# A change to a kernel

A Trainium2 kernel in Tile for eight cores. Each change is traced through the code before it is run; then its result is given, and at the end why.

## The inputs

From the reference program:

~~~python
kernel_name = 'mk_recurrent_d1_jaxref_r4_b1900b'
~~~

The reference program's inputs, by name, type and shape, before any split over the cores:

~~~text
L0_attn_x: bfloat16 [8, 1024, 256]
L0_attn_Wq: bfloat16 [256, 256]
L0_attn_Wk: bfloat16 [256, 256]
L0_attn_Wv: bfloat16 [256, 256]
L0_attn_Wo: bfloat16 [256, 256]
L0_attn_Wa: bfloat16 [256, 16]
L0_attn_ba: bfloat16 [16]
L0_attn_Wb: bfloat16 [256, 16]
L0_attn_bb: bfloat16 [16]
L0_attn_Wgd: bfloat16 [256, 128]
L0_attn_Wgu: bfloat16 [128, 256]
L0_attn_rms_w: bfloat16 [16, 16]
L0_attn_qcw: bfloat16 [256, 4]
L0_attn_qcb: bfloat16 [256]
L0_attn_kcw: bfloat16 [256, 4]
L0_attn_kcb: bfloat16 [256]
L0_attn_vcw: bfloat16 [256, 4]
L0_attn_vcb: bfloat16 [256]
L0_ffn_gate_w: bfloat16 [256, 8]
L0_ffn_w1: bfloat16 [8, 256, 512]
L0_ffn_b1: bfloat16 [8, 512]
L0_ffn_ln1_g: bfloat16 [8, 512]
L0_ffn_ln1_b: bfloat16 [8, 512]
L0_ffn_w2: bfloat16 [8, 512, 256]
L0_ffn_b2: bfloat16 [8, 256]
L0_ffn_ln_g: bfloat16 [256]
L0_ffn_ln_b: bfloat16 [256]
~~~

## The kernel

This version passes the check below. Parts that the changes do not touch are left out, as marked.

~~~python
import numpy as np
import concourse.bass as bass
import concourse.tile as tile
from concourse import mybir
from concourse.mybir import ActivationFunctionType as AF, AluOpType as ALU
F32 = mybir.dt.float32
BF = mybir.dt.bfloat16
U16 = mybir.dt.uint16
I32 = mybir.dt.int32
U32 = mybir.dt.uint32
AX = mybir.AxisListType
def input_shard_spec():
    return {"L0_attn_x": (("core_a", "core_b", "hbm"), None, None)}
def _consts():
    import ml_dtypes
    p = np.arange(128)
    c, t = p // 32, p % 32
    same = c[:, None] == c[None, :]
    tri_incl = (same & (t[:, None] <= t[None, :])).astype(np.float32)
    tri_excl = (same & (t[:, None] < t[None, :])).astype(np.float32)
    ind = (c[:, None] == np.arange(4)[None, :]).astype(np.float32)
    rep = lambda v: np.broadcast_to(np.asarray(v, np.float32)[None, :], (128, len(v)))
# ... lines 23 to 29 stand in the diff
    p64 = p % 64
    eye64 = (p64[:, None] == q[None, :]).astype(np.float32)
    eye32 = (t[:, None] == np.arange(32)[None, :]).astype(np.float32)
    samec = p64[:, None] // 32 == q[None, :] // 32
    strict = (samec & (p64[:, None] < q[None, :])).astype(np.float32)
    incl = (samec & (p64[:, None] <= q[None, :])).astype(np.float32)
    bfc = np.concatenate([ident, tri128, eye64, eye32, strict, strict, incl, incl], axis=1).astype(ml_dtypes.bfloat16)
    P2, Q2 = p64[:, None], q[None, :]
    masks = [(P2 // 2 == Q2 // 2) & (P2 % 2 == 0) & (Q2 % 2 == 1)]
    for m in (2, 4, 8):
        masks.append((P2 // (2 * m) == Q2 // (2 * m)) & ((P2 // m) % 2 == 1) & ((Q2 // m) % 2 == 0))
    mk = np.stack(masks, axis=1).astype(np.uint16).reshape(128, 4 * 64)
    return f32c, bfc, mk
def kernel(tc, ins, outs):
    from contextlib import ExitStack
# ... lines 45 to 53 left out
    xdr = xd.rearrange("(n p) d -> p n d", p=128)
    P = {k[3:]: v[tuple(slice(None) for _ in v.shape)] for k, v in ins.items()}
    es = ExitStack()
    with es:
        sb = es.enter_context(tc.sbuf_pool(name="sb", bufs=1))
        eps_ = ExitStack()
# ... lines 60 to 68 stand in the diff
            return ps.tile([128, 1024], BF, name=name, tag="bank")
        def ibank(name="ibank"):
# ... lines 71 to 80 stand in the diff
            xh = wk.tile([128, n], F32, name=f"rsx{n}{tag}")
            u = wk.tile([128, n], F32, name=f"rsu{n}{tag}")
            e.tensor_scalar(y[:].bitcast(I32), x.bitcast(I32), -0.5, float(0x5F3759DF), op0=ALU.mult, op1=ALU.add)
            e.tensor_scalar(xh[:], x, -0.5, None, op0=ALU.mult)
            for it in range(iters):
                e.tensor_tensor(u[:], y[:], y[:], op=ALU.mult)
                e.tensor_tensor(u[:], u[:], xh[:], op=ALU.mult)
                e.scalar_tensor_tensor(out if it == iters - 1 else y[:], u[:], 1.5, y[:], op0=ALU.add, op1=ALU.mult)
# ... lines 89 to 95 left out
        for n, c in enumerate(("qcw", "kcw", "vcw")):
            nc.scalar.dma_start(out=cw[:, 2 * n:2 * n + 2, :], in_=P["attn_" + c].rearrange("(k p) t -> p k t", p=128))
        nc.sync.dma_start(out=xt[:, 4:8], in_=xr[:, 4:8])
        gw = sb.tile([128, 2, 8], BF, name="gw")
        nc.scalar.dma_start(out=gw[:], in_=P["ffn_gate_w"].rearrange("(k p) f -> p k f", p=128))
        Wab = sb.tile([128, 2, 32], BF, name="Wab")
        nc.sync.dma_start(out=Wab[:, :, 0:16], in_=P["attn_Wa"].rearrange("(k p) f -> p k f", p=128))
# ... lines 103 to 109 stand in the diff
        nc.sync.dma_start(out=brow[:, 784:800], in_=P["attn_bb"].unsqueeze(0))
        for n, c in enumerate(("qcb", "kcb", "vcb")):
            nc.sync.dma_start(out=brow[:, n * 256:(n + 1) * 256], in_=P["attn_" + c].unsqueeze(0))
        mk = sb.tile([128, 4, 64], U16, name="mk")
        nc.sync.dma_start(out=mk[:], in_=mk_d.rearrange("p (l c) -> p l c", l=4))
        zero = ea.tile([128, 256], BF, name="zero")
        nc.vector.memset(zero[:], 0.0)
        nc.sync.dma_start(out=xdr, in_=zero[:, 0:256].unsqueeze(1).broadcast_to([128, 23, 256]))
# ... lines 118 to 138 left out
        ident, tri128, eye64, eye32 = bfc[:, 0:128], bfc[:, 128:256], bfc[:, 256:320], bfc[:, 320:352]
        LPmask = bfc[:, 352:608]
        rowlo, rowhi, par = f32c[:, 299:300], f32c[:, 300:301], (f32c[:, 301:302], f32c[:, 302:303])
        pairm = f32c[:, 303:335]
        ones = sb.tile([128, 128], BF, name="ones")
        nc.vector.memset(ones[:], 1.0)
        xnT = ea.tile([128, 2, 1027], BF, name="xnT")
# ... lines 146 to 151 stand in the diff
        vr = sb.tile([128, 8], F32, name="vr")
        xn = sb.tile([128, 8, 256], BF, name="xn")
        xT = ea.tile([128, 2, 1024], BF, name="xT")
        for hh in range(2):
            for i in range(4 * hh, 4 * hh + 4):
# ... lines 157 to 162 left out
            for i in range(4 * hh, 4 * hh + 4):
                nc.vector.tensor_scalar(xn[:, i], xt[:, i], mv[:, i, 0:1], rstd[:, i:i + 1], op0=ALU.subtract, op1=ALU.mult)
        for hh in range(2):
            b = bankbf()
            for k in range(2):
                for i in range(4):
# ... lines 169 to 175 stand in the diff
            nc.scalar.copy(out=xT[:, :, hh * 512:hh * 512 + 512], in_=b[:].rearrange("p (k n) -> p k n", k=2))
        bab = bank("bab")
        for i in range(8):
            o = bab[:, i * 32:(i + 1) * 32]
            nc.tensor.matmul(o, ones[0:1, :], brow[0:1, 768:800], start=True, stop=False)
# ... lines 181 to 184 left out
        nc.scalar.activation(sabf, bab[:, 0:256], AF.Exp, scale=-1.0)
# ... lines 186 to 191 left out
        la = sb.tile([128, 8, 16], F32, name="la")
        nc.scalar.activation(la[:], al[:], AF.Ln)
        bg = bank("bg")
        laf = la[:].rearrange("p i h -> p (i h)")
        nc.tensor.matmul(bg[:, 0:128], f32c[:, 0:128], laf, start=True, stop=True)
        nc.tensor.matmul(bg[:, 128:256], f32c[:, 128:256], laf, start=True, stop=True)
        ein = sb.tile([128, 2, 128], F32, name="ein")
        eng = sb.tile([128, 128], F32, name="eng")
        G = sb.tile([128, 16, 4], F32, name="G")
        nc.scalar.activation(ein[:].rearrange("p a b -> p (a b)"), bg[:, 0:256], AF.Exp)
# ... lines 202 to 214 stand in the diff
        nc.vector.tensor_tensor(beg[:], be[:], eng[:].rearrange("p (i h) -> p i h", h=16), op=ALU.mult)
        Wf = ea.tile([128, 4, 2, 768], BF, name="Wf")
        for t in range(4):
            cwb = wk.tile([128, 768], BF, name="cwb")
            for hh in range(2):
                b = ibank()
                for n in range(3):
                    nc.tensor.matmul(b[:, n * 128:(n + 1) * 128], cw[:, 3 * hh + n, t:t + 1].broadcast_to([128, 128]), ident, start=True, stop=True)
# ... lines 223 to 229 stand in the diff
        for k in range(2):
            nc.tensor.matmul(blg[:, 64:72], ones[:], gw[:, k], start=k == 0, stop=k == 1)
        sg = sb.tile([128, 8], F32, name="sg")
        nc.vector.tensor_copy(sg[:], blg[:, 64:72])
        lg = sb.tile([128, 8, 8], F32, name="lg")
        nc.vector.tensor_tensor(lg[:], mv[:, :, 0:1].broadcast_to([128, 8, 8]), sg[:].unsqueeze(1).broadcast_to([128, 8, 8]), op=ALU.mult)
        nc.vector.tensor_tensor(lg[:], blg[:, 0:64].rearrange("p (i e) -> p i e", e=8), lg[:], op=ALU.subtract)
        nc.vector.tensor_tensor(lg[:], lg[:], rstd[:].unsqueeze(2).broadcast_to([128, 8, 8]), op=ALU.mult)
# ... lines 238 to 246 left out
        for s_ in range(2):
            nc.vector.tensor_tensor(mask[s_][:], ixf[:, :, s_:s_ + 1].broadcast_to([128, 8, 8]), iota8.unsqueeze(1).broadcast_to([128, 8, 8]), op=ALU.is_equal)
        sel = sb.tile([128, 8, 8], BF, name="sel")
        nc.vector.tensor_tensor(sel[:], mask[0][:], mask[1][:], op=ALU.add)
        selv = sel[:].rearrange("p i e -> p (i e)")
        bpos = hbank("bpos")
# ... lines 253 to 259 stand in the diff
        nc.vector.tensor_tensor(gt[:], bcnt[:, 0:8].unsqueeze(2).broadcast_to([128, 8, 8]), f32c[:, 268:276].unsqueeze(1).broadcast_to([128, 8, 8]), op=ALU.is_gt)
        nt_ = sb.tile([128, 8], F32, name="nt_")
        nc.vector.tensor_reduce(nt_[:], gt[:], axis=AX.X, op=ALU.add)
        en = sb.tile([128, 3, 8], F32, name="en")
        prev = nt_[:]
        for q, sh in enumerate((1, 2, 4)):
# ... lines 266 to 269 left out
        nc.vector.tensor_tensor(base[:], prev, nt_[:], op=ALU.subtract)
        nc.vector.tensor_scalar(base[:], base[:], 128.0, None, op0=ALU.mult)
        slot = sb.tile([128, 8, 8], F32, name="slot")
        nc.vector.tensor_tensor(slot[:], bpos[:, 0:64].rearrange("p (i e) -> p i e", e=8), base[:].unsqueeze(1).broadcast_to([128, 8, 8]), op=ALU.add)
        slot_f = sb.tile([128, 2, 8], F32, name="slot_f")
        for s_ in range(2):
            nc.vector.tensor_tensor(mask[s_][:], mask[s_][:], slot[:], op=ALU.mult)
            nc.vector.tensor_reduce(slot_f[:, s_], mask[s_][:], axis=AX.X, op=ALU.add)
# ... lines 278 to 280 left out
        nc.vector.tensor_tensor(le[:], prev.unsqueeze(1).broadcast_to([128, 23, 8]), f32c[:, 276:299].unsqueeze(2).broadcast_to([128, 23, 8]), op=ALU.is_le)
        ejf = sb.tile([128, 24], F32, name="ejf")
        nc.vector.tensor_reduce(ejf[:, 0:23], le[:], axis=AX.X, op=ALU.add)
# ... lines 284 to 286 left out
        ohj = sb.tile([128, 24], BF, name="ohj")
        nc.vector.tensor_scalar(ohj[:, 0:23], ejf[:, 0:23], f32c[:, 335:336], None, op0=ALU.is_equal)
        for i in range(8):
            for s_ in range(2):
                sc = nc.gpsimd.indirect_dma_start(out=xd, out_offset=bass.IndirectOffsetOnAxis(ap=slot_i[:, s_, i:i + 1].bitcast(U32), axis=0), in_=xn[:, i], in_offset=None)
# ... lines 292 to 300 stand in the diff
        for f in range(4):
            nc.tensor.transpose(bt[:, f * 16:(f + 1) * 16], lgb[:, f * 128:(f + 1) * 128], ident[0:16, 0:16])
        lgT = sb.tile([128, 2, 8, 4], F32, name="lgT")
        nc.vector.tensor_copy(lgT[:].rearrange("p g e f -> p (g e) f"), bt[:, 0:64].rearrange("p (f n) -> p n f", f=4))
        lgTf = lgT[:].rearrange("p g e f -> p (g e f)")
        ss = sb.tile([128, 8, 32], F32, name="ss")
        rn = sb.tile([128, 8, 32], F32, name="rn")
        qk, VK, UW = [None] * 8, [None] * 8, [None] * 8
        sgd = sb.tile([128, 1024], BF, name="sgd")
        LP = [None] * 8
        X = [None] * 8
        def proj(q):
            for i in (2 * q, 2 * q + 1):
                b1 = bank()
                b2 = bank()
                qk[i] = wk.tile([128, 512], BF, name="qk", bufs=8)
                VK[i] = wk.tile([128, 2, 256], BF, name="VK", bufs=8)
                for (b, lo, n) in ((b1, 0, 512), (b2, 512, 256)):
                    nc.tensor.matmul(b[:, 0:n], ones[0:1, :], brow[0:1, lo:lo + n], start=True, stop=False)
                    for t in range(4):
                        for k in range(2):
# ... lines 322 to 329 stand in the diff
                b = bank()
                for k in range(2):
                    nc.tensor.matmul(b[:], Wgd[:, k], xnT[:, k, 3 + hh * 512:3 + hh * 512 + 512], start=k == 0, stop=k == 1)
                nc.scalar.activation(sgd[:, hh * 512:(hh + 1) * 512], b[:], AF.Silu)
        def front(q):
            g2 = slice(2 * q, 2 * q + 2)
            ssf, rnf = ss[:, g2].rearrange("p i h -> p (i h)"), rn[:, g2].rearrange("p i h -> p (i h)")
            nc.vector.tensor_scalar(ssf, ssf, 1e-12, None, op0=ALU.max)
            rsqrt(rnf, ssf, 64)
            sQ = wk.tile([128, 2, 16], F32, name="sQ")
            sK1 = wk.tile([128, 2, 16], F32, name="sK1")
            sK2 = wk.tile([128, 2, 16], F32, name="sK2")
            nc.vector.tensor_tensor(sQ[:], rn[:, g2, 0:16], eiv[:, 0, g2], op=ALU.mult)
            nc.vector.scalar_tensor_tensor(sK1[:], rn[:, g2, 16:32], -1.0, eiv[:, 1, g2], op0=ALU.mult, op1=ALU.mult)
            nc.vector.tensor_tensor(sK2[:], rn[:, g2, 16:32], beg[:, g2], op=ALU.mult)
# ... lines 345 to 351 stand in the diff
                for hf in range(2):
                    nc.tensor.transpose(b[:, (hf * 2) * 128:(hf * 2 + 1) * 128], VK[i][:, 1, hf * 128:(hf + 1) * 128], ident)
                    nc.tensor.transpose(b[:, (hf * 2 + 1) * 128:(hf * 2 + 2) * 128], qk[i][:, hf * 128:(hf + 1) * 128], ident)
                    nc.tensor.transpose(b[:, (4 + hf) * 128:(5 + hf) * 128], qk[i][:, 256 + hf * 128:384 + hf * 128], ident)
                TQ = wk.tile([128, 4, 2, 128], BF, name="TQ")
                TK = wk.tile([128, 2, 128], BF, name="TK")
                nc.vector.tensor_copy(TK[:].rearrange("p a n -> p (a n)"), b[:, 512:768])
# ... lines 359 to 366 stand in the diff
                        hf, a, rr = n // 4, (n // 2) % 2, n % 2
                        a = a ^ rr
                        r = r2 * 2 + rr
# ... lines 370 to 375 stand in the diff
                    xo = XT[i][:, rh * 8:rh * 8 + 8].rearrange("p (a h) c -> p a h c", h=2)[:, :, :, 1::2]
                    lo = LP[i][:, 2 * rh:2 * rh + 2].rearrange("p r f (k h c) -> p (r f) k h c", k=2, h=2)[:, :, 0, :, 1::2]
                    nc.vector.copy_predicated(xo, mk[:, 0, 1::2].unsqueeze(1).unsqueeze(1).broadcast_to([128, 4, 2, 32]), lo)
        def hd(e):
            r, hf, hp = e // 4, (e // 2) % 2, e % 2
            return r, hf, hp, hf * 8 + r * 2 + hp
        A2 = (slice(0, 64), slice(64, 128))
        NM = [None] * 16
        MT = [None] * 16
# ... lines 385 to 395 stand in the diff
            def pt(i, e):
                r, hf, hp, h = hd(e)
                return LP[i][:, r, hf, 128 + hp * 64:192 + hp * 64]
            def prod(rh, lh, rhs):
                b = ibank()
                for e8 in range(8):
# ... lines 402 to 407 stand in the diff
                return ap.rearrange("p j (b s m) -> p j b s m", s=2, m=m)[:, :, :, s, :]
            def first(lv, i, rh):
                m = 2 << lv
                mm = half(mk[:, lv + 1].unsqueeze(1).broadcast_to([128, 8, 64]), 0, m)
                R = RI[lv][cnt[lv] % 3]
                cnt[lv] += 1
                b = prod(rh, lambda e: nl(i, e), lambda e: X[i][:, e])
                nc.vector.copy_predicated(half(R[:], 0, m), mm, half(b, 0, m))
                return R
            def second(lv, i, rh, R):
                m = 2 << lv
                es8 = slice(rh * 8, rh * 8 + 8)
                b3 = prod(rh, lambda e: R[:, e - rh * 8], lambda e: XT[i][:, e])
                if m < 8:
                    b2 = prod(rh, lambda e: XT[i][:, e], lambda e: R[:, e - rh * 8])
                    nc.scalar.copy(out=half(X[i][:, es8], 0, m), in_=half(b2, 0, m))
                nc.scalar.copy(out=half(XT[i][:, es8], 1, m), in_=half(b3, 1, m))
# ... lines 425 to 437 stand in the diff
                    h = hd(e)[3]
                    for pa in A2:
                        o = b[pa].rearrange("p (k n) -> p k n", k=2)[:, :, h * 16:h * 16 + 16] if km else b[pa, h * 32:h * 32 + 32]
                        nc.tensor.matmul(o, lh(e)[pa], rhs(h)[pa], start=True, stop=True)
                return b
            vk = {i: VK[i][:].rearrange("p k (h d) -> p h k d", d=16) for i in (2 * q, 2 * q + 1)}
            Z, Y = {}, {}
            for i in vk:
# ... lines 446 to 458 stand in the diff
                for tl in range(2):
                    i = 2 * q + tl
                    for hf in range(2):
                        for r in range(4):
                            h0 = hf * 8 + r * 2
                            co = (tl * 2 + hf) * 64
                            nc.tensor.matmul(b[32 * r:32 * r + 32, co:co + 64], qk[i][pc, 256 + h0 * 16:288 + h0 * 16], UW[i][pc, h0:h0 + 2].rearrange("p h k d -> p k h d"), start=True, stop=True)
                nm = NM[q * 4 + c] = wk.tile([128, 2, 4, 32], BF, name="NM", bufs=8)
                gb = G[:, 4 * q:4 * q + 4, c].unsqueeze(2).broadcast_to([128, 4, 32])
                Gm = wk.tile([128, 4, 32], F32, name="Gm")
                GI = wk.tile([128, 4, 32], F32, name="GI")
                nc.gpsimd.tensor_tensor(Gm[:], gb, pairm.unsqueeze(1).broadcast_to([128, 4, 32]), op=ALU.mult)
                nc.gpsimd.tensor_tensor(GI[:], gb, eye32.unsqueeze(1).broadcast_to([128, 4, 32]), op=ALU.mult)
                gv = Gm[:].unsqueeze(2).broadcast_to([128, 4, 2, 32])
                nc.vector.tensor_tensor(nm[:].rearrange("p k a n -> p a k n"), b[:, 0:256].rearrange("p (a k n) -> p a k n", k=2, n=32), gv, op=ALU.mult)
                tm = wk.tile([128, 128], BF, name="tm", bufs=4)
# ... lines 475 to 480 stand in the diff
                qe = wk.tile([128, 256], BF, name="qe")
                nc.vector.tensor_tensor(qe[:].rearrange("p (h d) -> p h d", d=16), bv[:, :, 1], qk[i][:, 0:256].rearrange("p (h d) -> p h d", d=16), op=ALU.add)
                nc.scalar.copy(out=PU[i][:], in_=bv[:, :, 0])
                bt = bankbf()
# ... lines 485 to 490 stand in the diff
            for k in range(8 * q, min(8 * q + 8, 31)):
                i, c = k // 4, k % 4
                tl = i % 2
                b = bank()
                mt, nm = MT[q * 4 + c], NM[q * 4 + c]
                for hf in range(2):
                    for r in range(4):
# ... lines 498 to 503 stand in the diff
            for r in range(4):
                b = bank()
                pr = slice(32 * r, 32 * r + 32)
                for tl in range(2):
                    i = q * 2 + tl
                    for hf in range(2):
                        for c in range(4):
                            nc.tensor.matmul(b[32 * c:32 * c + 32, (tl * 2 + hf) * 32:(tl * 2 + hf) * 32 + 32], QE[i][pr, hf, 32 * c:32 * c + 32], S[i * 4 + c][pr, hf, :], start=True, stop=True)
# ... lines 512 to 517 stand in the diff
            so = wk.tile([128, 32], F32, name="so")
            nc.vector.tensor_reduce(so[:], sq[:].rearrange("p (h d) -> p h d", d=16), axis=AX.X, op=ALU.add)
            nc.vector.tensor_scalar(so[:], so[:], 1.0 / 16, 1e-6, op0=ALU.mult, op1=ALU.add)
            rsqrt(so[:], so[:], 32)
            og = wk.tile([128, 512], BF, name="og", bufs=1)
# ... lines 523 to 528 stand in the diff
                    nc.tensor.transpose(bt[:, (tl * 2 + k) * 128:(tl * 2 + k + 1) * 128], og2[:, tl * 256 + k * 128:tl * 256 + (k + 1) * 128], ident)
            oT = wk.tile([128, 512], BF, name="oT", bufs=1)
            nc.scalar.copy(out=oT[:], in_=bt[:, 0:512])
            by = bank()
            for tl in range(2):
                i = 2 * q + tl
                for k in range(2):
                    nc.tensor.matmul(by[:, tl * 256:(tl + 1) * 256], oT[:, (tl * 2 + k) * 128:(tl * 2 + k + 1) * 128], Wo2[:, k], start=k == 0, stop=k == 1)
                tmp = wk.tile([128, 256], BF, name="tmp", bufs=1)
# ... lines 538 to 549 stand in the diff
        eps_.close()
        lt = es.enter_context(tc.sbuf_pool(name="lt", bufs=1, reuse_waits="tile"))
        lngb = lt.tile([128, 2, 256], BF, name="lngb")
        nc.sync.dma_start(out=lngb[:, 0], in_=P["ffn_ln_g"].partition_broadcast(128))
        nc.sync.dma_start(out=lngb[:, 1], in_=P["ffn_ln_b"].partition_broadcast(128))
        res = lt.tile([128, 8, 256], BF, name="res")
        tg = [lt.tile([128, 2, 256], BF, name=f"tg{q}") for q in range(4)]
        for q in range(4):
# ... lines 558 to 561 left out
            nc.scalar.activation(tg[q][:].rearrange("p a f -> p (a f)"), b[:], AF.Tanh, scale=0.5)
        gf = []
        ejr = {}
        def ffn_h(j):
            if j % 2 == 0:
# ... lines 567 to 573 stand in the diff
                        if j == a == k == 0:
# ... lines 575 to 581 stand in the diff
            ea_ = nc.scalar.value_load(ej[0:1, j:j + 1], min_val=0, max_val=7)
            b = hbank()
            nc.tensor.matmul(b[:], ohj[:, j:j + 1].broadcast_to([128, 128]), b12[:, 0:512], start=True, stop=False)
            for k in range(2):
                nc.tensor.matmul(b[:], xgT[:, xo + k * 128:xo + (k + 1) * 128], w1f[:, bass.ds(e * 1024 + k * 512, 512)], start=False, stop=k == 1)
# ... lines 587 to 610 stand in the diff
            nc.scalar.copy(out=yg[:, j % 2], in_=by[:, 0:256])
            if j % 2 == 1 or j == 22:
                nt = j % 2 + 1
# ... lines 614 to 624 stand in the diff
            c1 = sb.tile([128, 8], F32, name="c1")
            c2 = sb.tile([128, 8], F32, name="c2")
            nc.scalar.activation(c1[:], dl[:], AF.Tanh, scale=0.5)
            nc.vector.tensor_scalar(c2[:], c1[:], -0.5, 0.5, op0=ALU.mult, op1=ALU.add)
            nc.vector.tensor_scalar(c1[:], c1[:], 0.5, 0.5, op0=ALU.mult, op1=ALU.add)
            y12 = lt.tile([128, 2, 8, 256], BF, name="y12")
            for i in range(8):
                for s_ in range(2):
                    nc.gpsimd.indirect_dma_start(out=y12[:, s_, i], out_offset=None, in_=yd, in_offset=bass.IndirectOffsetOnAxis(ap=slot_i[:, s_, i:i + 1].bitcast(U32), axis=0))
            gf[:] = [lt.tile([128, 256], BF, name=f"gf{i}") for i in range(8)]
# ... lines 635 to 641 stand in the diff
                nc.vector.bn_stats(hs[:], acc[:, i])
                nc.vector.bn_aggr(am[:, i], hs[:])
# ... lines 644 to 649 stand in the diff
                nc.vector.tensor_tensor(z[:], z[:], lngb[:, 1], op=ALU.add)
                th = wk.tile([128, 256], BF, name="th")
                nc.scalar.activation(th[:], z[:], AF.Tanh, scale=0.5)
# ... lines 653 to 679 stand in the diff
    tile_mesh_allgather_device(tc, all_d[:, :, :].flatten(), mine_d[:, :].flatten(), replica_groups=[list(range(8))])
    for r in range(8):
        (nc.sync, nc.scalar)[r % 2].dma_start(out=outs[0][r], in_=all_d[r])
~~~

## The check

Each version is built for the chip and then run in the instruction-level simulator with its race detector on. The run must end, and the outputs must be finite and agree with the reference within bounds. A version can fail by a data race, a semaphore race, a deadlock, NaN or inf, wrong values, a read of memory that it has not written, or a refusal by the build. The simulator fills memory that was never written with NaN and refuses most reads of bytes that still belong to an earlier tile. Tile gives a tile its slot at its first write; tiles of one tag take their slots in the order in which the code first writes them, while other ready work may be reordered; a deadlock over slots is found when the kernel is built. The race detector takes semaphore waits and drains, with what follows from them, as order. Queue order serves between TensorE's matmuls and transposes, except in the row-tile case below; on another engine it does not order a compute instruction's write after an earlier compute instruction's read, whatever the distance. It also counts as data races, when nothing orders them, two engines on one PSUM bank and 32-partition quadrant, reads included; two matmuls from different row tiles of one tiling mode into one bank and quadrant; and two Pool instructions in which different Q7 cores both read or both write the same 16 partitions, the cores being counted from each operand's start partition. A wait on an engine's compute instruction covers its earlier compute instructions. Most reads of SBUF or PSUM bytes last written under another tensor's name are refused, padding included.

## Change 1, to the kernel above

~~~diff
--- before.py
+++ after.py
@@ -23,7 +23,7 @@
     par = (p // 16) % 2
     pair = (par[:, None] == (np.arange(32) // 16)[None, :]).astype(np.float32)
     cols = np.stack([t < 16, t >= 16, par == 0, par == 1], axis=1).astype(np.float32)
-    f32c = np.concatenate([tri_incl, tri_excl, ind, rep(np.arange(8)), rep(128 * np.arange(8)), rep(np.arange(23)), cols, pair, p[:, None].astype(np.float32)], axis=1)
+    f32c = np.concatenate([tri_incl, tri_excl, ind, rep(np.arange(8)), rep(128 * np.arange(8)), rep(np.arange(23)), cols, pair, p[:, None].astype(np.float32), (p[:, None] == (p // 16)[None, :]).astype(np.float32)], axis=1)
     ident = np.eye(128, dtype=np.float32)
     tri128 = (p[:, None] < p[None, :]).astype(np.float32)
     q = np.arange(64)
@@ -60,9 +60,9 @@
         wk = es.enter_context(tc.sbuf_pool(name="wk", bufs=2))
         ea = eps_.enter_context(tc.sbuf_pool(name="ea", bufs=1))
         ps = es.enter_context(tc.psum_pool(name="ps", bufs=2))
-        ips = es.enter_context(tc.psum_pool(name="ips", bufs=3))
+        ips = es.enter_context(tc.psum_pool(name="ips", bufs=4))
         fps = es.enter_context(tc.psum_pool(name="fps", bufs=1))
-        hps = es.enter_context(tc.psum_pool(name="hps", bufs=2))
+        hps = es.enter_context(tc.psum_pool(name="hps", bufs=1))
         def bank(name="bank"):
             return ps.tile([128, 512], F32, name=name, tag="bank")
         def bankbf(name="bankbf"):
@@ -71,10 +71,12 @@
             return ips.tile([128, 512], F32, name=name, tag="ibank")
         def hbank(name="hbank"):
             return hps.tile([128, 512], F32, name=name, tag="hbank")
-        def fbank(name="fbank"):
-            return fps.tile([128, 512], F32, name=name, tag="fbank")
-        def fbankbf(name="fbankbf"):
-            return fps.tile([128, 1024], BF, name=name, tag="fbank")
+        fb = fps.tile([128, 512], F32, name="fb")
+        zt_v, y_v = fb[:, 0:256].bitcast(BF), fb[:, 256:512]
+        def ztbank():
+            return zt_v
+        def ybank():
+            return y_v
         def rsqrt(out, x, n, tag="", iters=2):
             e = nc.vector
             y = wk.tile([128, n], F32, name=f"rsy{n}{tag}")
@@ -103,7 +105,7 @@
         nc.sync.dma_start(out=Wab[:, :, 16:32], in_=P["attn_Wb"].rearrange("(k p) f -> p k f", p=128))
         for n, w in enumerate(("Wq", "Wk", "Wv")):
             nc.sync.dma_start(out=Wq[:, :, n * 256:(n + 1) * 256], in_=P["attn_" + w].rearrange("(k p) f -> p k f", p=128))
-        f32c = sb.tile([128, 336], F32, name="f32c")
+        f32c = sb.tile([128, 464], F32, name="f32c")
         nc.sync.dma_start(out=f32c[:], in_=f32c_d)
         brow = ea.tile([1, 800], BF, name="brow")
         nc.sync.dma_start(out=brow[:, 768:784], in_=P["attn_ba"].unsqueeze(0))
@@ -146,6 +148,14 @@
         nc.gpsimd.memset(xnT[:, :, 0:3], 0.0)
         XT = [None] * 8
         RI = [[sb.tile([128, 8, 64], BF, name=f"RI{l}{b}") for b in range(3)] for l in range(3)]
+        def xt_preset(i):
+            XT[i] = wk.tile([128, 16, 64], BF, name="XT", bufs=4)
+            nc.gpsimd.tensor_copy(XT[i][:], eye64.unsqueeze(1).broadcast_to([128, 16, 64]))
+        for i in range(4):
+            xt_preset(i)
+        for l in range(3):
+            for b_ in range(3):
+                nc.gpsimd.tensor_copy(RI[l][b_][:], eye64.unsqueeze(1).broadcast_to([128, 8, 64]))
         st = sb.tile([128, 8, 6], F32, name="st")
         mv = sb.tile([128, 8, 2], F32, name="mv")
         rstd = sb.tile([128, 8], F32, name="rstd")
@@ -169,7 +179,7 @@
                     nc.tensor.transpose(b[:, (k * 4 + i) * 128:(k * 4 + i + 1) * 128], xn[:, hh * 4 + i, k * 128:(k + 1) * 128], ident)
             nc.vector.tensor_copy(xnT[:, :, 3 + hh * 512:3 + hh * 512 + 512], b[:].rearrange("p (k n) -> p k n", k=2))
         for hh in range(2):
-            b = fbankbf()
+            b = ips.tile([128, 1024], BF, name="xTb", tag="ibank")
             for k in range(2):
                 for i in range(4):
                     nc.tensor.transpose(b[:, (k * 4 + i) * 128:(k * 4 + i + 1) * 128], xt[:, hh * 4 + i, k * 128:(k + 1) * 128], ident)
@@ -202,13 +212,13 @@
         nc.scalar.activation(eng[:], bg[:, 0:128], AF.Exp, scale=-1.0)
         bgc = hbank("bgc")
         for i in range(8):
-            if i % 2 == 0:
-                lab2 = wk.tile([128, 2, 16, 16], F32, name="lab", tag="X", bufs=3)
-                nc.gpsimd.tensor_copy(lab2[:].rearrange("p a h d -> p (a h) d"), la[:, i:i + 2].rearrange("p a h -> p (a h)").unsqueeze(2).broadcast_to([128, 32, 16]))
-            lab = lab2[:, i % 2]
             for hf in range(2):
                 c0 = (i * 2 + hf) * 4
-                nc.tensor.matmul(bgc[:, c0:c0 + 4], lab[:, hf * 8:hf * 8 + 8, :].rearrange("p h d -> p (h d)"), f32c[:, 256:260], start=True, stop=True)
+                nc.tensor.matmul(bgc[0:8, c0:c0 + 4], la[:, i, hf * 8:hf * 8 + 8], f32c[:, 256:260], start=True, stop=True)
+        csum = sb.tile([8, 64], F32, name="csum")
+        nc.vector.tensor_copy(csum[:], bgc[0:8, 0:64])
+        bgc = ips.tile([128, 512], F32, name="bgc2", tag="ibank")
+        nc.tensor.matmul(bgc[:, 0:64], f32c[0:8, 336:464], csum[:], start=True, stop=True)
         nc.scalar.activation(G[:].rearrange("p a c -> p (a c)"), bgc[:, 0:64], AF.Exp)
         eiv = ein[:].rearrange("p a (i h) -> p a i h", h=16)
         beg = sb.tile([128, 8, 16], F32, name="beg")
@@ -223,7 +233,7 @@
                 nc.scalar.copy(out=cwb[:, hh * 384:(hh + 1) * 384], in_=b[:, 0:384])
             for k in range(2):
                 (nc.vector, nc.gpsimd)[t // 3].tensor_tensor(Wf[:, t, k], Wq[:, k], cwb[:], op=ALU.mult)
-        blg = fbank("blg")
+        blg = ybank()
         for i in range(8):
             for k in range(2):
                 nc.tensor.matmul(blg[:, i * 8:(i + 1) * 8], xT[:, k, i * 128:(i + 1) * 128], gw[:, k], start=k == 0, stop=k == 1)
@@ -253,7 +263,7 @@
         nc.tensor.matmul(bpos[:, 0:64], tri128, selv, start=True, stop=False)
         for i in range(7):
             nc.tensor.matmul(bpos[:, (i + 1) * 8:64], ones[:], sel[:, i].unsqueeze(1).broadcast_to([128, 7 - i, 8]), start=False, stop=i == 6)
-        bcnt = hbank("bcnt")
+        bcnt = ybank()
         for i in range(8):
             nc.tensor.matmul(bcnt[:, 0:8], ones[:], sel[:, i], start=i == 0, stop=i == 7)
         gt = sb.tile([128, 8, 8], F32, name="gt")
@@ -292,9 +302,6 @@
                 tc.declare_no_dep(sc.ins, group="scatter", reason="rows are distinct")
                 tc.add_to_no_dep_group("scatter", sc.ins)
         xdr = xd.rearrange("(n p) d -> p n d", p=128)
-        for l in range(3):
-            for b_ in range(3):
-                nc.gpsimd.tensor_copy(RI[l][b_][:], eye64.unsqueeze(1).broadcast_to([128, 8, 64]))
         Wo2 = sb.tile([128, 2, 256], BF, name="Wo2")
         rwf = sb.tile([128, 2], F32, name="rwf")
         bt = hps.tile([128, 1024], BF, name="btg", tag="hbank")
@@ -322,8 +329,8 @@
                             nc.tensor.matmul(b[:, 0:n], xnT[:, k, i * 128 + t:i * 128 + t + 128], Wf[:, t, k, lo:lo + n], start=False, stop=(t == 3 and k == 1))
                 nc.scalar.activation(qk[i][:], b1[:], AF.Silu)
                 nc.scalar.activation(VK[i][:, 0], b2[:, 0:256], AF.Silu)
-                sq = wk.tile([128, 512], BF, name="sq", bufs=1)
-                nc.gpsimd.tensor_tensor(sq[:], qk[i][:], qk[i][:], op=ALU.mult)
+                sq = wk.tile([128, 512], BF, name="sq")
+                nc.scalar.activation(sq[:], qk[i][:], AF.Square)
                 nc.vector.tensor_reduce(ss[:, i], sq[:].rearrange("p (h d) -> p h d", d=16), axis=AX.X, op=ALU.add)
             if q % 2 == 1:
                 hh = q // 2
@@ -345,7 +352,7 @@
             for i in (2 * q, 2 * q + 1):
                 z3 = lambda ap: ap.rearrange("p (h d) -> p h d", d=16)
                 bc = lambda s_: s_[:, i - 2 * q].unsqueeze(2).broadcast_to([128, 16, 16])
-                nc.gpsimd.tensor_tensor(z3(qk[i][:, 0:256]), z3(qk[i][:, 0:256]), bc(sQ), op=ALU.mult)
+                (nc.vector if q == 0 else nc.gpsimd).tensor_tensor(z3(qk[i][:, 0:256]), z3(qk[i][:, 0:256]), bc(sQ), op=ALU.mult)
                 nc.vector.tensor_tensor(z3(VK[i][:, 1]), z3(qk[i][:, 256:512]), bc(sK1), op=ALU.mult)
                 nc.vector.tensor_tensor(z3(qk[i][:, 256:512]), z3(qk[i][:, 256:512]), bc(sK2), op=ALU.mult)
                 b = bankbf()
@@ -359,8 +366,8 @@
                 for hp in range(2):
                     nc.scalar.activation(TQ[:, :, hp, :], b[:, 0:512].rearrange("p (a n) -> p a n", a=4), AF.Copy, scale=par[hp])
                 LP[i] = wk.tile([128, 4, 2, 256], BF, name="LP", bufs=4)
-                XT[i] = wk.tile([128, 16, 64], BF, name="XT", bufs=4)
-                nc.gpsimd.tensor_copy(XT[i][:], eye64.unsqueeze(1).broadcast_to([128, 16, 64]))
+                if XT[i] is None:
+                    xt_preset(i)
                 for r2 in range(2):
                     bs = [bank(), bank()]
                     for n in range(8):
@@ -370,6 +377,7 @@
                         pr = slice(32 * r, 32 * r + 32)
                         pa = slice(64 * a, 64 * a + 64)
                         nc.tensor.matmul(bs[rr][pa, hf * 256:(hf + 1) * 256], TK[pr, hf, pa], TQ[pr, 2 * hf:2 * hf + 2, :, pa], start=True, stop=True)
+                    yield
                     for rr in range(2):
                         nc.vector.tensor_tensor(LP[i][:, r2 * 2 + rr], bs[rr][:].rearrange("p (f n) -> p f n", f=2), LPmask.unsqueeze(1).broadcast_to([128, 2, 256]), op=ALU.mult)
                 for rh in range(2):
@@ -385,11 +393,8 @@
         PU = [sb.tile([128, 16, 16], BF, name=f"PU{i}") for i in range(8)]
         QE = [sb.tile([128, 2, 128], BF, name=f"QE{i}") for i in range(8)]
         cnt = [0] * 3
-        def inv(q):
+        def helpers(q):
             units = [(i, rh) for i in (2 * q, 2 * q + 1) for rh in range(2)]
-            for i in (2 * q, 2 * q + 1):
-                X[i] = wk.tile([128, 16, 64], BF, name="X", tag="X", bufs=3)
-                UW[i] = wk.tile([128, 16, 2, 16], BF, name="UW", bufs=4)
             def nl(i, e):
                 r, hf, hp, h = hd(e)
                 return LP[i][:, r, hf, hp * 64:hp * 64 + 64]
@@ -402,6 +407,12 @@
                     for pa in A2:
                         nc.tensor.matmul(b[pa, e8 * 64:e8 * 64 + 64], lh(rh * 8 + e8)[pa], rhs(rh * 8 + e8)[pa], start=True, stop=True)
                 return b[:].rearrange("p (j c) -> p j c", j=8)
+            return units, nl, pt, prod
+        def invA(q):
+            units, nl, pt, prod = helpers(q)
+            for i in (2 * q, 2 * q + 1):
+                X[i] = wk.tile([128, 16, 64], BF, name="X", tag="X", bufs=3)
+                UW[i] = wk.tile([128, 16, 2, 16], BF, name="UW", bufs=4)
             def xinit(i, rh):
                 nc.vector.transpose(X[i][:, rh * 8:rh * 8 + 8].rearrange("p j c -> p (j c)"), XT[i][:, rh * 8:rh * 8 + 8].rearrange("p j c -> p (j c)"))
             def half(ap, s, m):
@@ -425,13 +436,15 @@
             steps = [(lv, i, rh) for lv in range(3) for (i, rh) in units]
             for u in units:
                 xinit(*u)
-            pend = [(steps[0], first(*steps[0]))]
+            pend = [(st_, first(*st_)) for st_ in steps[:2]]
             for n in range(len(steps)):
-                if n + 1 < len(steps):
-                    pend.append((steps[n + 1], first(*steps[n + 1])))
+                if n + 2 < len(steps):
+                    pend.append((steps[n + 2], first(*steps[n + 2])))
                 st_, R = pend.pop(0)
                 second(*st_, R)
                 yield
+        def invB(q):
+            units, nl, pt, prod = helpers(q)
             def solve(i, lh, rhs, km=False):
                 b = ibank()
                 for e in range(16):
@@ -446,13 +459,16 @@
                 b = solve(i, lambda e: XT[i][:, e], lambda h: vk[i][:, h])
                 Z[i] = wk.tile([128, 512], BF, name="Z")
                 nc.scalar.activation(Z[i][:], b[:], AF.Copy, scale=rowlo)
+                yield
             for i in vk:
                 b = solve(i, lambda e: nl(i, e), lambda h: Z[i][:, h * 32:h * 32 + 32], km=True)
                 Y[i] = wk.tile([128, 512], BF, name="Y")
                 nc.vector.scalar_tensor_tensor(Y[i][:], b[:], rowhi, VK[i][:].rearrange("p k n -> p (k n)"), op0=ALU.mult, op1=ALU.add)
+                yield
             for i in vk:
                 b = solve(i, lambda e: XT[i][:, e], lambda h: Y[i][:].rearrange("p (k n) -> p k n", k=2)[:, :, h * 16:h * 16 + 16])
                 nc.scalar.copy(out=UW[i][:].rearrange("p h k d -> p (h k d)"), in_=b[:])
+                yield
             for c in range(4):
                 b = bank()
                 pc = slice(32 * c, 32 * c + 32)
@@ -475,6 +491,7 @@
                 nc.gpsimd.tensor_tensor(tm[:].rearrange("p (a n) -> p a n", n=32), nm[:, 1], GI[:], op=ALU.add)
                 mt = MT[q * 4 + c] = wk.tile([128, 128], BF, name="MT", bufs=8)
                 nc.vector.transpose(mt[:], tm[:])
+                yield
             for i in vk:
                 b = solve(i, lambda e: pt(i, e), lambda h: UW[i][:, h].rearrange("p k d -> p (k d)"))
                 bv = b[:].rearrange("p (h k d) -> p h k d", k=2, d=16)
@@ -485,6 +502,7 @@
                 for hf in range(2):
                     nc.tensor.transpose(bt[:, hf * 128:(hf + 1) * 128], qe[:, hf * 128:(hf + 1) * 128], ident)
                 nc.scalar.copy(out=QE[i][:].rearrange("p a n -> p (a n)"), in_=bt[:, 0:256])
+                yield
         S = [sb.tile([128, 2, 32], BF, name=f"S{k}") for k in range(32)]
         nc.vector.memset(S[0][:], 0.0)
         def chain(q):
@@ -498,6 +516,7 @@
                         pr = slice(32 * r, 32 * r + 32)
                         co = (tl * 2 + hf) * 32
                         nc.tensor.matmul(b[pr, hf * 32:hf * 32 + 32], mt[pr, co:co + 32], S[k][pr, hf, :], start=True, stop=True)
+                yield
                 nc.vector.tensor_tensor(S[k + 1][:], b[:, 0:64].rearrange("p (a n) -> p a n", a=2), nm[:, 0, tl * 2:tl * 2 + 2], op=ALU.add)
         def outp(q):
             O = wk.tile([128, 2, 2, 4, 32], BF, name="O", bufs=1)
@@ -512,6 +531,7 @@
                 for tl in range(2):
                     nc.vector.tensor_tensor(O[:, tl, :, r, :], b[:, tl * 64:tl * 64 + 64].rearrange("p (b n) -> p b n", b=2),
                                             PU[q * 2 + tl][:].rearrange("p (f r h) d -> p f r (h d)", r=4, f=2)[:, :, r], op=ALU.add)
+            yield
             Of = O[:].rearrange("p a b r n -> p (a b r n)")
             sq = wk.tile([128, 512], BF, name="sqo", bufs=1)
             nc.vector.tensor_tensor(sq[:], Of, Of, op=ALU.mult)
@@ -523,6 +543,7 @@
             nc.vector.scalar_tensor_tensor(og[:], tg[q][:].rearrange("p a f -> p (a f)"), 1.0, Of, op0=ALU.add, op1=ALU.mult)
             og2 = og
             nc.vector.tensor_tensor(og2[:].rearrange("p (h d) -> p h d", d=16), og[:].rearrange("p (h d) -> p h d", d=16), so[:].unsqueeze(2).broadcast_to([128, 32, 16]), op=ALU.mult)
+            yield
             bt = bankbf()
             for tl in range(2):
                 for k in range(2):
@@ -538,12 +559,24 @@
                 nc.vector.tensor_tensor(tmp[:], by[:, tl * 256:(tl + 1) * 256], gf[i][:], op=ALU.mult)
                 nc.vector.tensor_tensor(res[:, i], tmp[:], xt[:, i], op=ALU.add)
             nc.sync.dma_start(out=mine_d.rearrange("(n p) d -> p n d", p=128)[:, 2 * q:2 * q + 2], in_=res[:, 2 * q:2 * q + 2])
+        def drain(*gs):
+            for g in gs:
+                for _ in g:
+                    pass
+        def mix(g, *hs):
+            for _ in g:
+                for h, n in hs:
+                    for _ in range(n):
+                        next(h, None)
+        def seq(*gs):
+            for g in gs:
+                yield from g
         proj(0)
-        front(0)
         proj(1)
+        drain(front(0))
         proj(2)
         proj(3)
-        front(1)
+        drain(front(1))
         nc.vector.tensor_scalar(rwf[:], rw[:], 0.5, None, op0=ALU.mult)
         for k in range(2):
             nc.gpsimd.tensor_scalar(Wo2[:, k], Wo[:, k], rwf[:, k:k + 1], None, op0=ALU.mult)
@@ -567,7 +600,7 @@
                 nt = min(2, 23 - j)
                 xg = wk.tile([128, 2, 256], BF, name="xg")
                 nc.sync.dma_start(out=xg[:, 0:nt], in_=xdr[:, j:j + nt])
-                bt = fbankbf()
+                bt = ztbank()
                 for a in range(nt):
                     for k in range(2):
                         tr = nc.tensor.transpose(bt[:, (a * 2 + k) * 128:(a * 2 + k + 1) * 128], xg[:, a, k * 128:(k + 1) * 128], ident)
@@ -575,7 +608,7 @@
                             tc.keep_in_program_order(tr)
                 ejr["x"] = xgT = wk.tile([128, 512], BF, name="xgT")
                 nc.scalar.copy(out=xgT[:, 0:nt * 256], in_=bt[:, 0:nt * 256])
-                ejr["y"] = wk.tile([128, 2, 256], BF, name="yg")
+                ejr["y"] = wk.tile([128, 2, 256], BF, name="yg", bufs=3)
             xgT = ejr["x"]
             xo = (j % 2) * 256
             e = nc.tensor.value_load(ej[0:1, j:j + 1], min_val=0, max_val=7)
@@ -587,24 +620,27 @@
             hs = wk.tile([128, 6], F32, name="hs")
             hm = wk.tile([128, 2], F32, name="hm")
             hr = wk.tile([128, 1], F32, name="hr")
+            hb = wk.tile([128, 512], BF, name="hb")
             nc.vector.bn_stats(hs[:], b[:])
+            nc.scalar.copy(out=hb[:], in_=b[:])
             nc.vector.bn_aggr(hm[:], hs[:])
             nc.vector.tensor_scalar(hm[:, 1:2], hm[:, 1:2], 1e-5, None, op0=ALU.add)
             rsqrt(hr[:], hm[:, 1:2], 1)
-            nb = wk.tile([128, 1], F32, name="nb")
-            nc.vector.scalar_tensor_tensor(nb[:], hm[:, 0:1], -1.0, hr[:], op0=ALU.mult, op1=ALU.mult)
             z = wk.tile([128, 512], BF, name="z", bufs=3)
-            nc.scalar.activation(z[:], b[:], AF.Identity, scale=hr[:], bias=nb[:])
+            nc.vector.tensor_scalar(z[:], hb[:], hm[:, 0:1], hr[:], op0=ALU.subtract, op1=ALU.mult)
             return e, ea_, z, ejr["y"]
         def ffn_y(j, e, ea_, z, yg):
-            bz = fbankbf()
+            bz = ztbank()
             oh = ohj[:, j:j + 1].broadcast_to([128, 128])
             for f in range(4):
                 nc.tensor.transpose(bz[:, f * 128:(f + 1) * 128], z[:, f * 128:(f + 1) * 128], ident)
             hT = wk.tile([128, 512], BF, name="hT")
             for f in range(4):
                 nc.scalar.activation(hT[:, f * 128:(f + 1) * 128], bz[:, f * 128:(f + 1) * 128], AF.Gelu, scale=lgTf[:, bass.ds(ea_ * 4 + f, 1)], bias=lgTf[:, bass.ds(ea_ * 4 + 32 + f, 1)])
-            by = fbank()
+            return j, e, hT, yg
+        def ffn_o(j, e, hT, yg):
+            oh = ohj[:, j:j + 1].broadcast_to([128, 128])
+            by = ybank()
             nc.tensor.matmul(by[:, 0:256], oh, b12[:, 512:768], start=True, stop=False)
             for f in range(4):
                 nc.tensor.matmul(by[:, 0:256], hT[:, f * 128:(f + 1) * 128], w2f[:, bass.ds(e * 1024 + f * 256, 256)], start=False, stop=f == 3)
@@ -614,11 +650,15 @@
                 nc.sync.dma_start(out=yd.rearrange("(n p) d -> p n d", p=128)[:, j + 1 - nt:j + 1], in_=yg[:, 0:nt])
         def ffn():
             st_ = ffn_h(0)
+            o = None
             for j in range(23):
                 nx = ffn_h(j + 1) if j < 22 else None
-                ffn_y(j, *st_)
-                st_ = nx
+                o2 = ffn_y(j, *st_)
+                if o is not None:
+                    ffn_o(*o)
+                o, st_ = o2, nx
                 yield
+            ffn_o(*o)
         def ffn_fin():
             dl = sb.tile([128, 8], F32, name="dl")
             nc.vector.tensor_tensor(dl[:], m8[:, :, 0], m8[:, :, 1], op=ALU.subtract)
@@ -635,7 +675,10 @@
             acc = lt.tile([128, 8, 256], BF, name="acc")
             am = sb.tile([128, 8, 2], F32, name="am")
             ar = sb.tile([128, 8], F32, name="ar")
+            yield
             for i in range(8):
+                if i % 2 == 0 and i:
+                    yield
                 nc.vector.scalar_tensor_tensor(acc[:, i], y12[:, 0, i], c1[:, i:i + 1], xn[:, i], op0=ALU.mult, op1=ALU.add)
                 nc.vector.scalar_tensor_tensor(acc[:, i], y12[:, 1, i], c2[:, i:i + 1], acc[:, i], op0=ALU.mult, op1=ALU.add)
                 hs = wk.tile([128, 6], F32, name="hs")
@@ -644,6 +687,8 @@
             nc.vector.tensor_scalar(am[:, :, 1], am[:, :, 1], 1e-5, None, op0=ALU.add)
             rsqrt(ar[:], am[:, :, 1], 8)
             for i in range(8):
+                if i % 2 == 0:
+                    yield
                 z = wk.tile([128, 256], BF, name="zf")
                 nc.vector.tensor_scalar(z[:], acc[:, i], am[:, i, 0:1], ar[:, i:i + 1], op0=ALU.subtract, op1=ALU.mult)
                 nc.vector.tensor_tensor(z[:], z[:], lngb[:, 0], op=ALU.mult)
@@ -653,27 +698,24 @@
                 nc.vector.tensor_scalar(th[:], th[:], 0.5, 0.5, op0=ALU.mult, op1=ALU.add)
                 nc.vector.tensor_tensor(gf[i][:], z[:], th[:], op=ALU.mult)
         F = ffn()
-        def run(g, nf):
-            for n, _ in enumerate(g):
-                for _ in range(nf):
-                    next(F, None)
-        run(inv(0), 0)
-        front(2)
-        run(inv(1), 1)
-        chain(0)
-        front(3)
-        run(inv(2), 1)
-        for _ in F:
-            pass
-        chain(1)
-        ffn_fin()
-        run(inv(3), 0)
-        outp(0)
-        chain(2)
-        outp(1)
-        chain(3)
-        outp(2)
-        outp(3)
+        FF = ffn_fin()
+        mix(invA(0), (F, 1))
+        B = seq(invB(0), front(2))
+        mix(invA(1), (F, 1), (B, 2))
+        drain(B)
+        B = seq(invB(1), front(3), chain(0))
+        mix(invA(2), (F, 1), (B, 2))
+        drain(B, F)
+        OG = seq(FF, chain(1), outp(0))
+        B = seq(invB(2), chain(2))
+        mix(invA(3), (B, 1), (OG, 1))
+        drain(B)
+        OG = seq(OG, outp(1))
+        mix(invB(3), (OG, 1))
+        C = chain(3)
+        OG = seq(OG, outp(2))
+        mix(C, (OG, 1))
+        drain(OG, outp(3))
         _finish(tc, nc, mine_d, all_d, outs)
 def _finish(tc, nc, mine_d, all_d, outs):
     from concourse.kernels.custom_comms.mesh import tile_mesh_allgather_device
~~~

### Trace

1. The diff in order, without judgement.
 - `_consts`: 128 columns appended to `f32c`. The tile goes from 336 to 464 columns.
 - PSUM pools: `ips` 3→4, `hps` 2→1, and one lasting tile `fb` in `fps`, viewed as `zt_v` (bf16) and `y_v` (fp32).
 - `XT[0..3]` and `RI` presets move earlier, into `xt_preset` and a loop.
 - The `xT` transposes go to an `ibank` tile. `blg` and `bcnt` go to `ybank()`.
 - `bgc`: `lab` is removed. `csum` [8,64] and a second matmul into `bgc2` are added.
 - `proj`: the square moves to ScalarE and `sq` gets two buffers. `front` puts one multiply on VectorE for q=0.
 - `front`, `chain`, `outp` and `ffn_fin` become generators. `inv` splits into `invA` and `invB`.
 - FFN: `hb` added, `nb` removed, `ffn_y` split with `ffn_o`, `yg` has three buffers.
 - Driver: `drain`, `mix` and `seq` replace `run`.

2. Constant width. 128+128+4+8+8+23+4+32+1 = 336, and the new block occupies 336:464, matching `f32c[0:8, 336:464]`. Entry (k,m) is 1 where k = m//16.

3. Does the new `bgc` give the old numbers? The first matmuls write rows 0:8, columns c0:c0+4, with c0 = 0, 4, …, 60. All 64 columns are covered before `nc.vector.tensor_copy(csum[:], bgc[0:8, 0:64])`. The second matmul has K=8, M=128, N=64, and out[m,c] = csum[m//16,c]. The old `lab` repeated each head 16 times, which is the same sum. Operands are SBUF and outputs are PSUM. Closed.

4. PSUM count: 2 (`ps`) + 4 (`ips`) + 1 (`fps`) + 1 (`hps`) = 8 banks of 2 KiB, which is exactly full. With one `hbank`, could `bcnt` wait on `bpos` for ever? `bpos` is read after `bcnt` is consumed, but `bcnt = ybank()` now lies in `fb`, so no slot is contested.

5. Do the two halves of `fb` disturb each other's accumulation? The Trainium skill's PSUM page says that a `first_mm` clears the bits of the whole bank in the quadrants written, and that a 2-byte transpose does so too. Within `ffn_o`, the group runs from `start=True` through f=0..3 with `stop=f == 3`, and no transpose is written between them. `ffn_h` and `ffn_y` come before it in code. All are TensorE writes to one tile, and same-bank accesses within a tensor are kept ordered, TensorE pairs by queue order. ScalarE reading `zt_v` against TensorE writing `y_v` is likewise a same-tensor, same-bank pair and is serialised. Closed for code order as printed.

6. FFN buffers. In trip j the code runs `ffn_h(j+1)`, `ffn_y(j)`, `ffn_o(j-1)`.
 - `hT(j)` is written in trip j and read in trip j+1, after `hT(j+1)` is written: two live, two buffers.
 - `yg` is first written in `ffn_o`, pair by pair, and three slots suffice.
 - `z(j+1)` waits one trip in three slots.
 - The last trip, j=22, has `nx = None`; it runs `ffn_o(21)`, and after the loop `ffn_o(22)` stores nt=1.
 - `hb` is written whole by ScalarE before VectorE reads it, and the reads of `b` by two engines share a tensor, so they are ordered.

7. Early presets. `eye64` is defined above the new loop. The first four `XT` tiles fill the four slots. `XT[4]` is written in `front(2)`, which `seq(invB(0), front(2))` places after the last `solve` using `XT[0]` and `XT[1]`. `front(3)` likewise follows `invB(1)`. `LP` follows the same order. `X` has three slots and is used only inside `invA`.

8. Now the driver: does every `chain(q)` follow `chain(q-1)` in the emitted order? `chain` reads `S[k]` in its matmul and, after the `yield`, writes `S[k + 1]`. Only `S[0]` has a memset. So `chain(1)` (k=8..15) is the only writer of `S[9..16]`, and `chain(2)` begins by reading `S[16]`.

9. First mixes. `invA` yields once per step: 3 levels × 4 units = 12. `invB` yields 2+2+2+4+2 = 12. `mix(invA(1), (F, 1), (B, 2))` gives B 24 advances and then `drain(B)`. In the next round B is `seq(invB(1), front(3), chain(0))`, with 12+4+8 = 24 yields, and `drain(B, F)` finishes it. So `S[1..8]` are written, and `F` is complete before `FF` starts. These rounds are in order.

10. Third round: `OG = seq(FF, chain(1), outp(0))`, `B = seq(invB(2), chain(2))`, `mix(invA(3), (B, 1), (OG, 1))`. Twelve trips give each generator 12 advances.
 - B: advances 1 to 12 reach the 12 yields of `invB(2)`. `chain(2)` has not begun.
 - OG: `ffn_fin` yields once after `ar`, three times at i=2,4,6 and four times at i=0,2,4,6 of the second loop, 8 in all. Advance 9 finishes `FF` and emits the matmuls of k=8. Advance 10 writes `S[9]` and emits k=9, advance 11 writes `S[10]` and emits k=10, advance 12 writes `S[11]` and emits k=11, stopping at its yield.
 
 So `chain(1)` has written only up to `S[11]` when the mix ends.

11. The next line is `drain(B)`, with B alone. Its first advance leaves `invB(2)` and enters `chain(2)`, k=16, i=4, c=0. `mt` is `MT[8]`, which is written. The operand `S[k][pr, hf, :]` is `S[16]`. No instruction emitted so far writes `S[16]`: that would be `chain(1)` at k=15, which needs OG's 17th advance, and OG resumes only in `mix(invB(3), (OG, 1))`, after this drain. Could the scheduler repair it? A dependency on a producer comes from accesses already traced. Here the read is traced first, so the later write is at most held behind the read. Reordering cannot supply the value.

12. Consequence. The matmul at k=16 takes its moving operand from a tile nothing has written. The rest of `chain(2)` then feeds that result into `S[17..24]`, but the read at k=16 comes first. A complaint by the builder about a tile without a slot is conceivable; the printed lines show the unwritten read itself.

13. Remaining places, briefly. `chain(3)` is created after `mix(invB(3), (OG, 1))`, which gives OG 12 more advances: 4 finish the yields of `chain(1)`, and the following ones enter `outp(0)`. `S[24]` is written by `chain(2)`, so that hand-over is in order. NM and MT have eight slots. `invB(2)` reuses those freed by `chain(0)`, while `invB(3)` reuses those of `chain(1)` as it proceeds. That is only a possible secondary concern.

14. Weighing. The constants, the PSUM sharing and the FFN pipelining close. The advance count in the third round does not: 12 advances against the 17 needed, and this holds on every schedule because it is fixed by the Python order. The forecast is a read of never-written memory, `S[16]`, at the first matmul of `chain(2)`.

Verdict before the run: it reads memory that it has not written, or goes out of bounds (chance of passing: 3 in 100).

### Result

The version read memory that it had not written, or went out of bounds.

~~~text
concourse.bass_interp.WorkerFailure: Worker process crashed during simulation: 1 (exit code 1), 2 (exit code 1), 3 (exit code 1), 4 (exit code 1), 5 (exit code 1), 6 (exit code 1), 7 (exit code 1), 8 (exit code 1)
Worker 1 raised RuntimeError: Attempt to read data for sbuf tensor S16_603 (id: 122) accessed memory that's uninitialized
(The other workers' errors are in this exception's `raised`, and on stderr.)
~~~

## Trying a fix

Steps 10 and 11 found this fault: the `S16` in the message is `S[16]`, read by `chain(2)` at k=16 when `chain(1)` has emitted only up to `S[11]`. The repair must finish `chain(1)` before `drain(B)`; draining that generator alone keeps `outp(0)` for the later mix.

~~~diff
--- before.py
+++ after.py
@@ -707,8 +707,9 @@
         mix(invA(2), (F, 1), (B, 2))
         drain(B, F)
-        OG = seq(FF, chain(1), outp(0))
+        C = chain(1)
+        OG = seq(FF, C, outp(0))
         B = seq(invB(2), chain(2))
         mix(invA(3), (B, 1), (OG, 1))
-        drain(B)
+        drain(C, B)
         OG = seq(OG, outp(1))
         mix(invB(3), (OG, 1))
~~~

Draining `C` emits the write of `S[16]` before `chain(2)` starts; `OG` then meets an exhausted generator and goes on to `outp(0)`. `chain(1)` also ends before `invB(3)` reuses its NM and MT slots. No tile or bank is added. The remaining risk is a fault the early stop hid, chiefly in the shared bank `fb`, where a transpose moved into an open `ybank()` group would spoil sums. A pass is more likely than not. Chance of passing: 70 in 100.

The patched version passed the check.

The patched version passes, so the read of `S[16]` now follows its writer; it was not run on a chip. The patch cures the fault. It gives up the interleaving of the last trips of `chain(1)` with `invB(3)`, while `outp(0)` stays in that mix. `(OG, 2)` in the `invA(3)` mix would also supply the 17 advances, but no run tested it. The feared spoiling of sums in `fb` did not show.

## Why change 1 failed

The deciding rule comes from the code: a generator emits nothing past its `yield` until it is advanced, and `drain(B)` does not advance OG. Only `S[0]` has a memset, so a state's reader must be emitted after its writer. Before the change `chain` was a plain function, and the driver called `chain(1)` whole before `chain(2)`.

A chip would be harmed (not run): the read is traced before its writer, so `chain(2)` would start from whatever bytes lie there.

The trace in hindsight. The forecast was right. Steps 10 and 11 decided it, and a recount confirms them.

Step 13 leaves open a concern over the NM and MT slots that `invB(3)` takes over from `chain(1)`; a count closes it. In the failing version `invB(3)` makes its first NM and MT after six yields, so OG has had six more advances by then. `chain(1)` ends on the fifth, so its reads are already emitted. The patched version empties `chain(1)` before `invB(3)` starts.

The result settles the doubt in step 12 about "a tile without a slot": the build went through, and the simulator reported the unwritten read.

To carry over. When kernel code is split into Python generators advanced by counted `next` calls, count the yields up to each producer's write and check that no other generator, whether drained or advanced in a mix, emits a reader first.
